# A change to a kernel

A Trainium2 kernel in raw Bass. Each change is traced through the code before it is run; then its result is given, and at the end why.

## The inputs

From the reference program:

~~~python
kernel_name = 'mk_conv_preact_d4_conv_nhwc32_r2_df3bb2'
~~~

The reference program's inputs, by name, type and shape:

~~~text
x: float32 [32, 32, 32, 32]
L0_conv_weight: float32 [1, 32, 32, 32, 32, 9]
L0_conv_bias_p: float32 [1, 32, 32, 32]
L0_conv_gamma: float32 [32]
L0_conv_beta: float32 [32]
L1_conv_weights: float32 [32, 32, 32, 32, 3, 3]
L2_conv_weight: float32 [1, 32, 32, 32, 32, 9]
L2_conv_bias_p: float32 [1, 32, 32, 32]
L2_conv_gamma: float32 [32]
L2_conv_beta: float32 [32]
L3_conv_weight: float32 [32, 32, 560, 32]
L3_conv_idx_a: int32 [496]
L3_conv_idx_b: int32 [496]
~~~

## The kernel

This version passes the check below. Parts that the changes do not touch are left out, as marked.

~~~python
from contextlib import ExitStack
import concourse.bass as bass
from concourse import mybir
F32 = mybir.dt.float32
F16 = mybir.dt.float16
BF16 = mybir.dt.bfloat16
I32 = mybir.dt.int32
ALU = mybir.AluOpType
ACT = mybir.ActivationFunctionType
X = mybir.AxisListType.X
P = 128
B = C = H = W = 32
G = 4
V = 32 // G
TAPS = 3
STATE = V * W * B
BLOCK = W * B
BLOCKS = 8
PIECES = 4
COLS = W // PIECES
CHUNKS = BLOCKS * PIECES
KINDS = 3
REACH = TAPS * C
CHUNK = KINDS * COLS * REACH
PIECE = COLS * B
ABS_DVE = 2048
SLOTS = 8
FIRST_SLOT = (0, 0, 4)
FRONT = 8
XSLOTS = 4
GN_COUNT = C * H * 2
BN_COUNT = B * H * W
GN_EPS = 1e-5
BN_EPS = 1e-5
HALF_SCALE = 1024.0
MASKS = 2
PAIRS = W * (W - 1) // 2
FEATS = 2 * W + PAIRS
PT = 4
TILED = PT * P
SQUARES = TILED - PAIRS
C4 = 4
NK = V * C // C4
POS = G * C4
FCOL = POS * B
PART = C * B
KPART = C // C4
GROUP = 4
NGROUP = NK // GROUP
WSLOTS = 4
WSTEP = PT * POS * W
HALF = GROUP // 2
GT = GROUP * PT
GCOLS = GROUP * C4 * B
OWN = HALF * C4 * W
ASLOTS = 2
BSLOTS = 4
FSLOTS = 8
LSLOTS = 3
TILES = NK * PT
PILED = 5
def build(nc, x, w_conv, bias, gamma_beta, w_pairs, w_own, mats, sel_rows, sel_index, split, out):
    ctx = ExitStack()
    with ctx:
        def sb(name, shape, dt):
            return ctx.enter_context(nc.sbuf_tensor(name, shape, dt))
        def sem(name):
            return ctx.enter_context(nc.semaphore(name))
        def sems(name, n):
            return [sem(f"{name}{i}") for i in range(n)]
        state_a = sb("state_a", [P, STATE + BLOCK], F32)
        state_b = sb("state_b", [P, STATE + BLOCK], F32)
# ... lines 73 to 85 left out
        MB = BLOCKS * B
# ... lines 87 to 98 left out
        rest = as_f32[:, CHUNK:CHUNK + PIECES * PIECE].rearrange("p (j n) -> p j n", j=PIECES)
        sq_row = as_f32[:, 3 * CHUNK // 2:3 * CHUNK // 2 + BLOCK].rearrange("p (h n) -> p h n", h=2)
        sq_out = stats[:, 0, :]
        sel_i = as_f32[:, 0:TILED].bitcast(I32)
        flat = wring.rearrange("p s n -> p (s n)")
        first = SLOTS // 2 * CHUNK
        wpairs = flat[:, first:first + WSLOTS * WSTEP].rearrange("p (s n) -> p s n", s=WSLOTS)
        own_w = flat[:, 0:4 * OWN].rearrange("p (h k n) -> p h k n", h=2, k=2)
        own_x, own_xsq = (flat[:, 4 * OWN + k * GCOLS:4 * OWN + (k + 1) * GCOLS] for k in range(2))
        first = 4 * OWN + 2 * GCOLS
        parts = flat[:, first:first + 4 * PART].bitcast(F16).rearrange("p (s g n) -> p s g n", s=2, g=G)
        flat16 = signs.rearrange("p s n -> p (s n)")
        hi_lo = flat16[:, 0:4 * PART].rearrange("p (s k n) -> p s k n", s=2, k=2)
        ring = flat16[:, 4 * PART:4 * PART + GROUP * FCOL].rearrange("p (s n) -> p s n", s=GROUP)
        feats = state_b[:, 0:FSLOTS * FCOL].rearrange("p (s n) -> p s n", s=FSLOTS)
        left = state_b[:, FSLOTS * FCOL:(FSLOTS + LSLOTS) * FCOL].rearrange("p (s n) -> p s n", s=LSLOTS)
        BESIDE = (FSLOTS + LSLOTS) * FCOL
        xn = state_b[:, BESIDE:BESIDE + 2 * PART].rearrange("p (s n) -> p s n", s=2)
        psum = ctx.enter_context(nc.psum_tensor("psum", [P, 8, 512], F32))
        x_in = sems("x_in", BLOCKS)
        consts_in = sem("consts_in")
        mats_in = sem("mats_in")
# ... lines 121 to 165 left out
        lo_split = sem("lo_split")
        squared = sem("squared")
        split_out = sems("split_out", V)
        parts_in = sems("parts_in", V)
        ring_made = sem("ring_made")
        pairs_in = sems("pairs_in", WSLOTS)
        own_in = sems("own_in", 2)
        own_copied = sem("own_copied")
        own_used = sem("own_used")
        gathered = sem("gathered")
        left_made = sem("left_made")
        feats_made = sem("feats_made")
        mixed = sem("mixed")
        result_made = sem("result_made")
        out_sem = sem("out_sem")
        block = ctx.enter_context(nc.Block())
        states = [(state_a, state_b), (state_a, state_b), (state_b, state_a)]
        def blk(t, m):
            return t[:, m * BLOCK:(m + 1) * BLOCK]
        def rows_of(t, e):
            return t[:, e * 512:(e + 1) * 512]
        def normed(layer, m, j):
            aux = states[layer][1]
            first = (m + 1) * BLOCK + j * PIECE
            return aux[:, first:first + PIECE]
        def at(e):
            return (e % 2, e // 2) if e < FRONT else divmod(e, PIECES)
        def order(m, j):
            return 2 * j + m if m < 2 else PIECES * m + j
        def needed(n):
            m, j = divmod(n, PIECES)
            return order(min(m + 1, BLOCKS - 1), j)
        def slot(layer, n):
            return (n + FIRST_SLOT[layer]) % (PIECES if layer == 1 else SLOTS)
        def loads(layer, n):
            if layer == 0:
                return n // SLOTS + 1
            if layer == 1:
                return CHUNKS // SLOTS + n // PIECES + 1
            early = CHUNKS // SLOTS + (CHUNKS // PIECES if slot(2, n) < PIECES else 0)
            return early + n // SLOTS + 1
        def wait_normed(eng, layer, e):
            if layer == 1 and e < FRONT:
                eng.wait_ge(front_made, FRONT + e + 1)
            else:
                eng.wait_ge(norm_made[layer], e + 1 - (FRONT if layer == 1 else 0))
        def normalise(eng, layer, e):
            m, j = at(e)
# ... lines 214 to 219 left out
            else:
                old, new = (t.rearrange("p (q t b) -> p q t b", t=2, b=B) for t in (old, new))
                m_op, r_op = (t[:, j * PIECE // 2:(j + 1) * PIECE // 2].rearrange("p (q b) -> p q b", b=B)
                              .unsqueeze(2).to_broadcast([P, COLS // 2, 2, B]) for t in (mean, rstd))
            return (lambda: eng.tensor_tensor(new, old, m_op, ALU.subtract)), (lambda: eng.tensor_tensor(new, new, r_op, ALU.mult))
        def halves(layer, e):
            m, j = at(e)
            return normed(layer, m, j).bitcast(F16).rearrange("p (k n) -> p k n", k=2)
        @block.sync
        def _(sp):
            def load_weights(layer, n):
                s = slot(layer, n)
                sp.dma_start(wring[:, s, :], w_conv[layer][n]).then_inc(w_in[s], 16)
            def load_pairs(k):
                sp.dma_start(wpairs[:, k % WSLOTS, :], w_pairs[k]).then_inc(pairs_in[k % WSLOTS], 16)
            def load_own(grp, half):
                sp.dma_start(own_w[:, half, :, :], w_own[grp, half]).then_inc(own_in[half], 16)
            def signed(n):
                sp.wait_ge(signs_made, n + 1)
                sp.wait_ge(abs_made, n + 1)
            for m in range(BLOCKS):
                sp.dma_start(blk(state_a, m), blk(x, m)).then_inc(x_in[m], 16)
            sp.dma_start(mats_sb[:, :, :], mats).then_inc(mats_in, 16)
            for n in range(CHUNKS):
                if n >= SLOTS:
                    signed(n - SLOTS)
                load_weights(0, n)
            for n in range(CHUNKS):
                if n < PIECES:
                    signed(CHUNKS - SLOTS + n)
                else:
                    sp.wait_ge(conv_done, CHUNKS + n - PIECES + 1)
                load_weights(1, n)
                if n >= CHUNKS // 2 and n % PIECES == 0:
# ... lines 254 to 256 left out
            for n in range(PIECES, CHUNKS):
                if n < SLOTS:
                    sp.wait_ge(conv_done, 2 * CHUNKS - SLOTS + n + 1)
                else:
                    signed(CHUNKS + n - SLOTS)
                load_weights(2, n)
            signed(2 * CHUNKS - PIECES - 1)
            for k in range(WSLOTS):
                load_pairs(k)
            signed(2 * CHUNKS - 1)
            for half in range(2):
                load_own(0, half)
            def put_split(i):
                sp.wait_ge(hi_split, i + 1)
                sp.wait_ge(lo_split, i + 1)
                sp.dma_start(split[i].rearrange("k p n -> p k n"), hi_lo[:, i % 2, :, :]).then_inc(split_out[i], 16)
            def get_parts(i):
                sp.wait_ge(split_out[i], 16)
                if i >= 2:
                    sp.wait_ge(ring_made, (i - 1) * KPART)
                for side in range(2):
                    for k in range(2):
                        first = (2 * side + k) * W
                        sp.dma_start(parts[first:first + W, i % 2, :, :],
                                     split[i, k].rearrange("(g w) n -> w g n", g=G)).then_inc(parts_in[i], 16)
            for i in range(2):
                put_split(i)
                get_parts(i)
            for k in range(NK):
                sp.wait_ge(mixed, PT * (k + 1))
                if k + WSLOTS < NK:
                    load_pairs(k + WSLOTS)
                grp, half = k // GROUP, k % GROUP // HALF
                if k % HALF == 0 and grp + 1 < NGROUP:
                    sp.wait_ge(own_used, 2 * grp + half + 1)
                    load_own(grp + 1, half)
                if k % (2 * GROUP) == 2 * GROUP - 1 and (grp + 3) // 2 < V:
                    put_split((grp + 3) // 2)
                if k % (2 * GROUP) == 0 and 2 <= grp // 2 + 1 < V:
                    get_parts(grp // 2 + 1)
                if k % HALF == 1 and k > HALF:
                    done = k // HALF
                    sp.wait_ge(result_made, 2 + done)
                    cols = slice((done - 1) * HALF * C4 * B, done * HALF * C4 * B)
                    sp.dma_start(out[:, cols], state_a[:, cols]).then_inc(out_sem, 16)
            sp.wait_ge(result_made, 2 + 2 * NGROUP)
            cols = slice((2 * NGROUP - 1) * HALF * C4 * B, 2 * NGROUP * HALF * C4 * B)
            sp.dma_start(out[:, cols], state_a[:, cols]).then_inc(out_sem, 16)
            sp.wait_ge(out_sem, 16 * 2 * NGROUP)
        @block.gpsimd
        def _(pool):
            for dst, src in [(sel_i, sel_index), (row_id[:, :], sel_rows), (gb_sb[:, :], gamma_beta),
                             (bias_sb[0][:, :], bias[0]), (bias_sb[1][:, :], bias[1])]:
                pool.dma_start(dst, src).then_inc(consts_in, 16)
            pool.memset(nothing, 0.0).then_inc(nothing_set, 1)
            centre = [0]
            def xn_of(layer, e, made):
                if layer != 1:
                    pool.wait_ge(norm_made[layer], e - XSLOTS + 1)
                sub, mul = normalise(pool, layer, e)
                sub().then_inc(centred, 1)
                centre[0] += 1
                pool.wait_ge(centred, centre[0])
                mul().then_inc(made, 1)
            def low_half(layer, e):
                pool.wait_ge(hi_made, CHUNKS * (layer // 2) + e + 1)
                hv = halves(layer, e)
                pool.tensor_tensor(hv[:, 1, :], xn_ring[:, e % XSLOTS, :], hv[:, 0, :], ALU.subtract).then_inc(norm_made[layer], 1)
            def copy_near(layer, n):
                m, j = divmod(n, PIECES)
                wait_normed(pool, layer, order(m, j))
                if n >= PIECES:
                    pool.wait_ge(conv_done, CHUNKS * layer + n - PIECES + 1)
                dst, src = near[:, j, :], normed(layer, m, j)
                if layer != 1:
                    dst, src = dst.bitcast(F16), src.bitcast(F16)
                pool.tensor_copy(dst, src).then_inc(near_made, 1)
            for layer in range(3):
                pool.wait_ge(gn_ready[layer], 1)
                ready = 0
                for n in range(CHUNKS):
                    upto = min(CHUNKS, needed(n) + 3)
                    for e in range(ready, upto):
                        if e >= FRONT:
                            xn_of(layer, e, norm_made[1] if layer == 1 else xn_made)
                        if layer != 1 and e:
                            low_half(layer, e - 1)
                        if layer != 1 and e == CHUNKS - 1:
                            low_half(layer, e)
                    ready = max(ready, upto)
                    copy_near(layer, n)
            def copy_ring(k):
                if k % (2 * GROUP) == 0:
                    pool.wait_ge(parts_in[k // GROUP // 2], 16 * 2 * 2)
                if k >= GROUP:
                    pool.wait_ge(gathered, (k - GROUP + 1) * PT)
                pool.tensor_copy(ring[:, k % GROUP, :].rearrange("p (g n) -> p g n", g=G),
                                 parts[:, k // KPART % 2, :, k % KPART * C4 * B:(k % KPART + 1) * C4 * B]).then_inc(ring_made, 1)
            def copy_own(grp):
                pool.wait_ge(part_made, grp // 2 + 1)
                if grp:
                    pool.wait_ge(own_used, 2 * grp)
                pool.tensor_copy(own_x, xn[:, grp // 2 % 2, grp % 2 * GCOLS:(grp % 2 + 1) * GCOLS]).then_inc(own_copied, 1)
            for i in range(1, PILED):
                pool.wait_ge(squares[3], i + 1)
                if i > 1:
                    pool.wait_ge(piled, i - 1)
                pool.tensor_tensor(blk(state_b, 0), blk(state_b, 0), blk(state_b, i), ALU.add).then_inc(piled, 1)
            m_op, r_op = (t[:, 0:B].unsqueeze(1).to_broadcast([P, C, B]) for t in (mean, rstd))
            def normalise_part(i):
                if i >= 2:
                    pool.wait_ge(squared, 2 * (i - 1))
                    pool.wait_ge(hi_split, i - 1)
                    pool.wait_ge(lo_split, i - 1)
                    pool.wait_ge(own_copied, 2 * (i - 1))
                dst, src = (t.rearrange("p (c b) -> p c b", b=B) for t in (xn[:, i % 2, :], state_a[:, i * PART:(i + 1) * PART]))
                pool.tensor_tensor(dst, src, m_op, ALU.subtract).then_inc(part_centred, 1)
                pool.wait_ge(part_centred, i)
                pool.tensor_tensor(dst, dst, r_op, ALU.mult).then_inc(part_made, 1)
            pool.wait_ge(part_made, 1)
            normalise_part(1)
            for grp in range(NGROUP):
                copy_ring(grp * GROUP)
                copy_ring(grp * GROUP + 1)
                copy_own(grp)
                if grp % 2 and grp // 2 + 2 < V:
                    normalise_part(grp // 2 + 2)
                copy_ring(grp * GROUP + 2)
                copy_ring(grp * GROUP + 3)
        CONSTS = 16 * 5
        @block.scalar
        def _(act):
            def take_root(out, inv, nth):
                act.wait_ge(inverse, nth)
                act.activation(out, inv, ACT.Sqrt).then_inc(root, 1)
            def square(layer):
                st, aux = states[layer]
                for m in range(BLOCKS):
                    if layer == 0:
                        act.wait_ge(x_in[m], 16)
                    else:
                        act.wait_ge(state_done[0], m + 1)
                    act.activation(blk(aux, m), blk(st, m), ACT.Square).then_inc(squares[layer], 1)
            def sign_of(layer, n):
                done = CHUNKS * (layer // 2) + n
                act.wait_ge(w_in[slot(layer, n)], 16 * loads(layer, n))
                if done:
                    act.wait_ge(signs_made, done)
                act.activation(unused[:, :], wring[:, slot(layer, n), ABS_DVE:], ACT.Abs, accum_out=abs_sums[:, CHUNKS + n:CHUNKS + n + 1])
                act.activation(signs[:, n % PIECES, :], wring[:, slot(layer, n), :], ACT.Sign).then_inc(signs_made, 1)
            def high_half(layer, e):
                if e < FRONT:
                    act.wait_ge(front_made, FRONT * layer + e + 1)
                else:
                    act.wait_ge(xn_made, (CHUNKS - FRONT) * (layer // 2) + e - FRONT + 1)
                act.activation(halves(layer, e)[:, 0, :], xn_ring[:, e % XSLOTS, :], ACT.Copy).then_inc(hi_made, 1)
            def load_beyond(layer, n):
                m, j = divmod(n, PIECES)
                wait_normed(act, layer, needed(n))
                for quad, other in ((0, m + 1), (G - 1, m - 1)):
                    q = slice(quad * C, (quad + 1) * C)
                    src = normed(layer, other, j)[q, :] if 0 <= other < BLOCKS else nothing[q, :]
                    act.dma_start(beyond[q, j, :], src).then_inc(beyond_in[j], 16)
            def used(layer, n):
                if n >= PIECES:
                    act.wait_ge(conv_done, CHUNKS * layer + n - PIECES + 1)
            def square_half(layer, e):
                m = layer // 2
                if e or m:
                    act.wait_ge(rows_squared, 2 * BLOCKS * m + e)
                act.wait_ge(bank_free[e % 2], 1 + BLOCKS * layer + e // 2 + 1)
                act.activation(sq_out, rows_of(states[layer][1], e), ACT.Square,
                               accum_out=square_sums[:, e:e + 1]).then_inc(rows_squared, 1)
            def square_row(e):
                act.wait_ge(bank_free[e % 2], 1 + BLOCKS + e // 2 + 1)
                if e >= 2:
                    act.wait_ge(row_summed, e - 1)
                act.activation(sq_row[:, e % 2, :], rows_of(state_b, e), ACT.Square).then_inc(row_squared, 1)
            act.wait_ge(nothing_set, 1)
            for layer in range(3):
# ... lines 437 to 486 left out
            for i in range(V):
                act.wait_ge(transposed, i + 1)
                act.activation(blk(state_b, i), blk(state_a, i), ACT.Square).then_inc(squares[3], 1)
            take_root(rstd[:, 0:B], tmp_a[:, 0:B], 6)
            def high(i):
                act.wait_ge(part_made, i + 1)
                if i >= 2:
                    act.wait_ge(split_out[i - 2], 16)
                act.activation(hi_lo[:, i % 2, 0, :], xn[:, i % 2, :], ACT.Copy, scale=HALF_SCALE).then_inc(hi_split, 1)
            def square_own(grp):
                act.wait_ge(part_made, grp // 2 + 1)
                if grp:
                    act.wait_ge(own_used, 2 * grp)
                act.activation(own_xsq, xn[:, grp // 2 % 2, grp % 2 * GCOLS:(grp % 2 + 1) * GCOLS],
                               ACT.Square).then_inc(squared, 1)
            high(0)
            square_own(0)
            high(1)
            for n in range(TILES):
                grp, t = n // GT, n % GT
                if t == GT // 2 + 3 and grp + 1 < NGROUP:
                    square_own(grp + 1)
                if t == GT // 2 + 5 and grp % 2 and grp // 2 + 2 < V:
                    high(grp // 2 + 2)
                act.wait_ge(gathered, n + 1)
                if n >= LSLOTS:
                    act.wait_ge(feats_made, n - LSLOTS + 1)
                act.activation(left[:, n % LSLOTS, :], psum[:, n % ASLOTS, :], ACT.Copy,
                               scale=1.0 / HALF_SCALE / HALF_SCALE).then_inc(left_made, 1)
        @block.vector
        def _(dve):
            chain = [0]
            def link(ins):
                chain[0] += 1
                ins.then_inc(dve_chain, 1)
                dve.wait_ge(dve_chain, chain[0])
            def inverse_root(out, var, tmp, eps, nth):
                link(dve.tensor_scalar(var, var, eps, None, ALU.add))
                dve.reciprocal(tmp, var).then_inc(inverse, 1)
                dve.wait_ge(root, nth)
                link(dve.tensor_tensor(tmp, out, out, ALU.mult))
                link(dve.tensor_tensor(tmp, tmp, var, ALU.mult))
                link(dve.tensor_scalar(tmp, tmp, -0.5, 1.5, ALU.mult, ALU.add))
                link(dve.tensor_tensor(out, out, tmp, ALU.mult))
            dve.memset(sc[:, :], 0.0).then_inc(bank_free[0], 1)
            dve.memset(abs_sums[:, :], 0.0).then_inc(sums_cleared, 1)
            dve.memset(row_sums[:, 0:1], 0.0).then_inc(bank_free[1], 1)
            dve.memset(row_sums[:, 1:2], 0.0).then_inc(result_made, 2)
            dve.wait_ge(consts_in, CONSTS)
            dve.tensor_scalar(sel[:, :], sel_i, row_id[:, 0:1], None, ALU.is_equal).then_inc(sel_made, 1)
            def sum_rows(side, src, m, layer):
                dve.tensor_reduce(red[:, side, m * B:(m + 1) * B], blk(src, m).rearrange("p (h b) -> p b h", b=B), X,
                                  ALU.add).then_inc(gn_red[layer], 1)
            for layer in range(3):
# ... lines 541 to 556 left out
                inverse_root(rs, tb, ta, GN_EPS, (1, 3, 4)[layer])
                dve.tensor_scalar(rs, rs, 1.0 if layer == 1 else HALF_SCALE, None, ALU.mult).then_inc(gn_ready[layer], 1)
                dve.wait_ge(gn_ready[layer], 1)
                for e in range(FRONT):
# ... lines 561 to 565 left out
                if layer == 1:
                    link(dve.memset(sums, 0.0))
                    link(dve.memset(sums_sq, 0.0))
                    for e in range(2 * BLOCKS):
# ... lines 570 to 572 left out
                        dve.transpose(rows_of(scratch, e).rearrange("p (w b) -> p w b", b=B),
                                      psum[:, h, :].rearrange("p (w o) -> p w o", o=C)).then_inc(bank_free[h], 1)
                        dve.wait_ge(bank_free[h], 1 + BLOCKS + m + 1)
                        link(dve.tensor_tensor(sums[:, cols], sums[:, cols], rows_of(scratch, e), ALU.add))
# ... lines 577 to 585 left out
                def evacuate(e):
                    m, h = divmod(e, 2)
                    raw = rows_of(scratch, e).rearrange("p (w b) -> p w b", b=B)
                    dve.wait_ge(conv_done, CHUNKS * layer + PIECES * m + 3 + h)
                    dve.transpose(raw, psum[:, h, :].rearrange("p (w o) -> p w o", o=C)).then_inc(bank_free[h], 1)
                    dve.wait_ge(bank_free[h], 1 + BLOCKS * layer + m + 1)
                    dve.tensor_reduce(row_sums[:, e * 16:(e + 1) * 16], raw, X, ALU.add).then_inc(rows_summed, 1)
                for n in range(CHUNKS):
# ... lines 594 to 596 left out
                    dve.tensor_reduce(abs_sums[:, n:n + 1], wring[:, slot(layer, n), 0:ABS_DVE],
                                      X, ALU.add, apply_absolute_value=True).then_inc(abs_made, 1)
                    if n % PIECES == 3:
                        evacuate(2 * (n // PIECES))
# ... lines 601 to 653 left out
            for side in range(2):
                dve.wait_ge(gn_acc[3] if side == 0 else gn_sums[3], 1)
                link(dve.tensor_reduce(red[:, side, 0:B], psum[:, 4 + side, :].rearrange("p (c b) -> p b c", b=B), X, ALU.add))
            mn, rs, ta, tb = (t[:, 0:B] for t in (mean, rstd, tmp_a, tmp_b))
# ... lines 658 to 663 left out
            link(dve.tensor_tensor(first, old, m_op, ALU.subtract))
            dve.tensor_tensor(first, first, r_op, ALU.mult).then_inc(part_made, 1)
            def low(i):
                dve.wait_ge(part_made, i + 1)
                dve.wait_ge(hi_split, i + 1)
                dve.scalar_tensor_tensor(hi_lo[:, i % 2, 1, :], xn[:, i % 2, :], HALF_SCALE, hi_lo[:, i % 2, 0, :],
                                         ALU.mult, ALU.subtract).then_inc(lo_split, 1)
            def add_result(half):
                dve.wait_ge(mixed, (half + 1) * HALF * PT)
                cols = slice(half * HALF * C4 * B, (half + 1) * HALF * C4 * B)
                dve.tensor_tensor(state_a[:, cols], psum[:, 6 + half % 2, 0:HALF * C4 * B], state_a[:, cols], ALU.add
                                  ).then_inc(result_made, 1)
            low(0)
            low(1)
            for n in range(TILES):
# ... lines 679 to 681 left out
                if n % (HALF * PT) == 3 and n > HALF * PT:
                    add_result(n // (HALF * PT) - 1)
                dve.wait_ge(left_made, n + 1)
                if n >= FSLOTS:
                    dve.wait_ge(mixed, n - FSLOTS + 1)
# ... lines 687 to 690 left out
        def _(pe):
            def conv(layer, it, j, started):
# ... lines 693 to 725 left out
                if not binary:
                    views = rest.rearrange("p j (q h b) -> p j q h b", q=2, b=B)
                    for q in range(2):
                        for g in range(G):
                            col = (2 * j + q) * P
                            last = pe.matmul(psum[g * B:(g + 1) * B, col // 512, col % 512:col % 512 + P], views[:, j, q, g, :],
                                             identity, start=False, stop=False, skip_group_check=True)
                last.then_inc(conv_done, 1)
            pe.wait_ge(mats_in, 16)
            for layer in range(3):
# ... lines 736 to 749 left out
                else:
                    pe.wait_ge(row_summed, 2 * BLOCKS)
                    for side, total in enumerate((sums, sums_sq)):
                        by_t = total.rearrange("p (q t b) -> p q t b", t=2, b=B)
                        for t in range(2):
                            last = pe.matmul(psum[:, 4 + side, :], everywhere, by_t[:, :, t, :], start=(t == 0), stop=(t == 1))
                last.then_inc(gn_sums[layer], 1)
                with pe.Fori(0, BLOCKS) as it:
                    started = set()
# ... lines 759 to 763 left out
                pe.wait_ge(abs_red[m], 1)
                pe.matmul(psum[:, 4, 0:1], everywhere, abs_sum[:, :], start=True, stop=True).then_inc(abs_total[m], 1)
                pe.wait_ge(bn_sums_in[m], 1)
                pe.matmul(psum[:, 4, 8:10], same_channel, sc[:, 2:4], start=True, stop=True).then_inc(bn_sums[m], 1)
                pe.wait_ge(relu_red[m], 1)
                pe.matmul(psum[:, 4, 24:25], everywhere, sc[:, 13:14], start=True, stop=True).then_inc(relu_total[m], 1)
            def squares_of(i):
                for h in range(2):
                    last = pe.matmul(psum[:, 5, :], same_pair, state_b[:, (2 * i + h) * 512:(2 * i + h + 1) * 512],
                                     start=(i == PILED and h == 0), stop=(i == 0 and h == 1))
                return last
            for i in range(V):
# ... lines 776 to 779 left out
                if i == V - 1:
                    last.then_inc(gn_acc[3], 1)
                if i > PILED:
                    pe.wait_ge(squares[3], i)
# ... lines 784 to 788 left out
            pe.wait_ge(sel_made, 1)
            def gather(j, t):
                if t % PT == 0:
                    pe.wait_ge(ring_made, j * GROUP + (t // PT + 1))
                for side in range(2):
                    half = slice(side * 2 * W, (side + 1) * 2 * W)
                    bank = (0, ASLOTS)[side] + t % (ASLOTS, BSLOTS)[side]
                    last = pe.matmul(psum[:, bank, :], sel[half, t % PT * P:(t % PT + 1) * P],
                                     ring[half, t // PT, :], start=True, stop=True)
                last.then_inc(gathered, 1)
            def own_terms(half):
                for k in range(2):
                    for c in range(HALF * C4):
                        n = half * HALF * C4 + c
                        for g in range(G):
                            q = slice(g * W, (g + 1) * W)
                            last = pe.matmul(psum[q, 6 + half, c * B:(c + 1) * B], own_w[q, half, k, c * W:(c + 1) * W],
                                             (own_x, own_xsq)[k][q, n * B:(n + 1) * B],
                                             start=(k == 0 and c == 0), stop=False, skip_group_check=True)
                last.then_inc(own_used, 1)
            def mix(j, t):
                s = t // PT
                if t % PT == 0:
                    pe.wait_ge(pairs_in[s], j * 16 + 16)
                pe.wait_ge(feats_made, j * GT + (t + 1))
                wt = wpairs[:, s, :].rearrange("p (t c g o) -> p t c g o", t=PT, c=C4, g=G)
                f = feats[:, t % FSLOTS, :].rearrange("p (g c b) -> p g c b", g=G, c=C4)
                for c in range(C4):
                    for g in range(G):
                        col = (s % HALF * C4 + c) * B
                        last = pe.matmul(psum[g * W:(g + 1) * W, 6 + s // HALF, col:col + B], wt[:, t % PT, c, g, :],
                                         f[:, g, c, :], start=False, stop=(t % (HALF * PT) == HALF * PT - 1),
                                         skip_group_check=True)
                last.then_inc(mixed, 1)
            def group(j, ahead):
                for t in range(GT):
                    if t == 0:
                        pe.wait_ge(own_copied, j + 1)
                        pe.wait_ge(squared, j + 1)
                    if t % (GT // 2) == 0:
                        pe.wait_ge(own_in[t // (GT // 2)], j * 16 + 16)
                        pe.wait_ge(result_made, j * 2 + (t // (GT // 2) + 1))
                    for n in range(t + ASLOTS, t + 2 * ASLOTS) if t % ASLOTS == 0 else ():
                        if n < GT or ahead:
                            pe.wait_ge(left_made, j * GT + (n - ASLOTS + 1))
                            if n < GT:
                                gather(j, n)
                            else:
                                gather(j + 1, n - GT)
                    if t % (GT // 2) == 0:
                        own_terms(t // (GT // 2))
                    mix(j, t)
            for t in range(ASLOTS):
                gather(0, t)
            with nc.Fori(0, NGROUP - 1, engines=bass.OrderedEngineSet([pe.engine]), head_slot={pe.engine: 0}) as j:
                group(j, True)
            group(NGROUP - 1, False)
def _chunks(np, w):
    m, j, q = (np.arange(n) for n in (BLOCKS, PIECES, G))
    row = np.zeros((BLOCKS, KINDS, G), int)
    tap = np.zeros((KINDS, G), int)
    for kind, quad, out_row, k in ((0, 0, 1, 0), (0, 1, 1, 1), (0, 2, 1, 2), (0, 3, 0, 0),
                                   (1, 0, 3, 2), (1, 1, 2, 0), (1, 2, 2, 1), (1, 3, 2, 2),
                                   (2, 0, 0, 1), (2, 1, 0, 2), (2, 2, 3, 0), (2, 3, 3, 1)):
        row[:, kind, quad] = PIECES * m + out_row
        tap[kind, quad] = k
    col = np.arange(W)[:, None] + np.arange(TAPS) - 1
    col_tap = np.broadcast_to(TAPS - 1 - np.arange(TAPS), (W, TAPS)).copy()
    col[0, 0], col_tap[0, 0] = 0, 0
    col[W - 1, TAPS - 1], col_tap[W - 1, TAPS - 1] = W - 1, TAPS - 1
    w = w[row, np.broadcast_to(tap, row.shape)]
    w = w[:, :, :, col, col_tap]
    w = w.reshape(BLOCKS, KINDS, G, PIECES, COLS, TAPS, C, C)
    return w.transpose(0, 3, 2, 6, 1, 4, 5, 7).reshape(CHUNKS, P, CHUNK)
def _rearranged(np, inputs):
    x = inputs["x"]
    xs = x.reshape(B, C, H, V, G).transpose(4, 1, 3, 2, 0).reshape(P, STATE)
    w0 = inputs["L0_conv_weight"].reshape(C, C, H, W, TAPS, TAPS).transpose(3, 5, 2, 4, 1, 0)
    w1 = inputs["L1_conv_weights"].transpose(0, 5, 1, 4, 3, 2)
    w2 = inputs["L2_conv_weight"].reshape(C, C, H, W, TAPS, TAPS).transpose(2, 4, 3, 5, 1, 0)
    w0, w1, w2 = (_chunks(np, w) for w in (w0, w1, w2))
    b0 = inputs["L0_conv_bias_p"].reshape(C, H, V, G).transpose(3, 0, 2, 1).reshape(P, BLOCKS * W)
    b2 = inputs["L2_conv_bias_p"].reshape(C, V, G, W).transpose(2, 0, 1, 3).reshape(P, BLOCKS * W)
    gb = np.stack([np.tile(inputs[n], G) for n in
                   ("L0_conv_gamma", "L0_conv_beta", "L2_conv_gamma", "L2_conv_beta")], axis=1)
    w3 = inputs["L3_conv_weight"].reshape(C // C4, C4, V, G, FEATS, W).transpose(0, 1, 3, 2, 4, 5)
    tiled = np.concatenate([w3[..., 2 * W:, :], w3[..., W:W + SQUARES, :]], axis=4).reshape(C // C4, C4, G, V, PT, P, W)
    pairs3 = tiled.transpose(3, 0, 5, 4, 1, 2, 6).reshape(NK, P, WSTEP)
    own3 = w3[..., :2 * W, :].reshape(C // C4 // GROUP, 2, HALF * C4, G, V, 2, W, W).copy()
    own3[:, :, :, :, :, 1, :SQUARES] = 0.0
    own3 = own3.transpose(4, 0, 1, 3, 6, 5, 2, 7).reshape(NGROUP, 2, P, 2 * OWN)
    p = np.arange(P)
    mats = np.stack([p[:, None] // (2 * C) == p // (2 * C), np.ones((P, P), bool), p[:, None] % C == p % C,
                     p[:, None] % C // 2 == p % C // 2, p[:, None] == p], axis=1).astype(np.float32)
    own = np.arange(SQUARES, dtype=np.int32)
    sides = [np.concatenate([inputs[n].astype(np.int32), own]) for n in ("L3_conv_idx_a", "L3_conv_idx_b")]
    index = np.repeat(np.stack(sides), 2 * W, axis=0)
    row = (np.arange(P) % W).astype(np.float32)[:, None]
    return {"x": xs, "w0": w0, "w1": w1, "w2": w2, "b0": b0, "b2": b2, "gb": gb, "pairs3": pairs3, "own3": own3,
            "mats": mats, "row": row, "index": index}
def kernel(**inputs):
    import numpy as np
    import concourse.bacc as bacc
    from concourse.bass_utils import run_bass_kernel_spmd as run
    arrays = {k: np.ascontiguousarray(v) for k, v in
              _rearranged(np, {k: np.asarray(v) for k, v in inputs.items()}).items()}
    nc = bacc.Bacc("TRN2", target_bir_lowering=False, num_devices=1)
    a = {k: nc.dram_tensor(f"in_{k}", v.shape, mybir.dt.from_np(v.dtype), kind="ExternalInput").ap()
         for k, v in arrays.items()}
    split = nc.dram_tensor("split", (V, 2, P, PART), F16, kind="Internal").ap()
    out = nc.dram_tensor("out_0", (P, STATE), F32, kind="ExternalOutput").ap()
    build(nc, a["x"], [a["w0"], a["w1"], a["w2"]], [a["b0"], a["b2"]], a["gb"], a["pairs3"], a["own3"], a["mats"],
          a["row"], a["index"], split, out)
    r = run(nc, [{f"in_{k}": v for k, v in arrays.items()}], core_ids=[0])
    got = r.results[0]["out_0"].reshape(G, W, V, C, B)
    return np.ascontiguousarray(got.transpose(4, 3, 2, 0, 1).reshape(B, C, H, W))
~~~

## The check

Each version is built for the chip and then run in the instruction-level simulator with its race detector on. The run must end, and the outputs must be finite and agree with the reference within bounds. A version can fail by a data race, a semaphore race, a deadlock, NaN or inf, wrong values, a read of memory that it has not written, or a refusal by the build. The simulator fills memory that was never written with NaN and refuses most reads of bytes that still belong to an earlier tile.

## Change 1, to the kernel above

~~~diff
--- before.py
+++ after.py
@@ -52,14 +52,16 @@
 HALF = GROUP // 2
 GT = GROUP * PT
 GCOLS = GROUP * C4 * B
-OWN = HALF * C4 * W
+OWN = G // 2 * C4 * W
+STEP = WSTEP + OWN
+HCOLS = HALF * C4 * B
 ASLOTS = 2
 BSLOTS = 4
 FSLOTS = 8
 LSLOTS = 3
 TILES = NK * PT
 PILED = 5
-def build(nc, x, w_conv, bias, gamma_beta, w_pairs, w_own, mats, sel_rows, sel_index, split, out):
+def build(nc, x, w_conv, bias, gamma_beta, w_pairs, mats, sel_rows, sel_index, split, out):
     ctx = ExitStack()
     with ctx:
         def sb(name, shape, dt):
@@ -102,10 +104,9 @@
         sel_i = as_f32[:, 0:TILED].bitcast(I32)
         flat = wring.rearrange("p s n -> p (s n)")
         first = SLOTS // 2 * CHUNK
-        wpairs = flat[:, first:first + WSLOTS * WSTEP].rearrange("p (s n) -> p s n", s=WSLOTS)
-        own_w = flat[:, 0:4 * OWN].rearrange("p (h k n) -> p h k n", h=2, k=2)
-        own_x, own_xsq = (flat[:, 4 * OWN + k * GCOLS:4 * OWN + (k + 1) * GCOLS] for k in range(2))
-        first = 4 * OWN + 2 * GCOLS
+        wsteps = flat[:, first:first + WSLOTS * STEP].rearrange("p (s n) -> p s n", s=WSLOTS)
+        own_x = flat[:, 0:2 * GCOLS].rearrange("p (u n) -> p u n", u=2)
+        first = 2 * GCOLS
         parts = flat[:, first:first + 4 * PART].bitcast(F16).rearrange("p (s g n) -> p s g n", s=2, g=G)
         flat16 = signs.rearrange("p s n -> p (s n)")
         hi_lo = flat16[:, 0:4 * PART].rearrange("p (s k n) -> p s k n", s=2, k=2)
@@ -169,7 +170,7 @@
         parts_in = sems("parts_in", V)
         ring_made = sem("ring_made")
         pairs_in = sems("pairs_in", WSLOTS)
-        own_in = sems("own_in", 2)
+        step_begun = sem("step_begun")
         own_copied = sem("own_copied")
         own_used = sem("own_used")
         gathered = sem("gathered")
@@ -231,9 +232,7 @@
                 s = slot(layer, n)
                 sp.dma_start(wring[:, s, :], w_conv[layer][n]).then_inc(w_in[s], 16)
             def load_pairs(k):
-                sp.dma_start(wpairs[:, k % WSLOTS, :], w_pairs[k]).then_inc(pairs_in[k % WSLOTS], 16)
-            def load_own(grp, half):
-                sp.dma_start(own_w[:, half, :, :], w_own[grp, half]).then_inc(own_in[half], 16)
+                sp.dma_start(wsteps[:, k % WSLOTS, :], w_pairs[k]).then_inc(pairs_in[k % WSLOTS], 16)
             def signed(n):
                 sp.wait_ge(signs_made, n + 1)
                 sp.wait_ge(abs_made, n + 1)
@@ -264,8 +263,6 @@
             for k in range(WSLOTS):
                 load_pairs(k)
             signed(2 * CHUNKS - 1)
-            for half in range(2):
-                load_own(0, half)
             def put_split(i):
                 sp.wait_ge(hi_split, i + 1)
                 sp.wait_ge(lo_split, i + 1)
@@ -286,10 +283,7 @@
                 sp.wait_ge(mixed, PT * (k + 1))
                 if k + WSLOTS < NK:
                     load_pairs(k + WSLOTS)
-                grp, half = k // GROUP, k % GROUP // HALF
-                if k % HALF == 0 and grp + 1 < NGROUP:
-                    sp.wait_ge(own_used, 2 * grp + half + 1)
-                    load_own(grp + 1, half)
+                grp = k // GROUP
                 if k % (2 * GROUP) == 2 * GROUP - 1 and (grp + 3) // 2 < V:
                     put_split((grp + 3) // 2)
                 if k % (2 * GROUP) == 0 and 2 <= grp // 2 + 1 < V:
@@ -346,17 +340,25 @@
                     ready = max(ready, upto)
                     copy_near(layer, n)
             def copy_ring(k):
-                if k % (2 * GROUP) == 0:
+                if k % (2 * GROUP) == 0 and k < NK:
                     pool.wait_ge(parts_in[k // GROUP // 2], 16 * 2 * 2)
                 if k >= GROUP:
                     pool.wait_ge(gathered, (k - GROUP + 1) * PT)
                 pool.tensor_copy(ring[:, k % GROUP, :].rearrange("p (g n) -> p g n", g=G),
                                  parts[:, k // KPART % 2, :, k % KPART * C4 * B:(k % KPART + 1) * C4 * B]).then_inc(ring_made, 1)
-            def copy_own(grp):
+            def copy_own(grp, half):
                 pool.wait_ge(part_made, grp // 2 + 1)
                 if grp:
-                    pool.wait_ge(own_used, 2 * grp)
-                pool.tensor_copy(own_x, xn[:, grp // 2 % 2, grp % 2 * GCOLS:(grp % 2 + 1) * GCOLS]).then_inc(own_copied, 1)
+                    pool.wait_ge(own_used, GROUP * (grp - 1) + HALF * (half + 1))
+                first = grp % 2 * GCOLS + half * HCOLS
+                pool.wait_ge(ring_made, grp * GROUP + HALF * (half + 1))
+                for g in range(G):
+                    q = g % 2 * 2 * W
+                    if g:
+                        pool.wait_ge(own_copied, (2 * grp + half) * G + g)
+                    pool.tensor_copy(own_x[q:q + W, g // 2, half * HCOLS:(half + 1) * HCOLS],
+                                     xn[g * W:(g + 1) * W, grp // 2 % 2, first:first + HCOLS]).then_inc(own_copied, 1)
+                pool.wait_ge(own_copied, (2 * grp + half + 1) * G)
             for i in range(1, PILED):
                 pool.wait_ge(squares[3], i + 1)
                 if i > 1:
@@ -365,10 +367,10 @@
             m_op, r_op = (t[:, 0:B].unsqueeze(1).to_broadcast([P, C, B]) for t in (mean, rstd))
             def normalise_part(i):
                 if i >= 2:
-                    pool.wait_ge(squared, 2 * (i - 1))
+                    pool.wait_ge(squared, 4 * G * (i - 1))
                     pool.wait_ge(hi_split, i - 1)
                     pool.wait_ge(lo_split, i - 1)
-                    pool.wait_ge(own_copied, 2 * (i - 1))
+                    pool.wait_ge(own_copied, 4 * G * (i - 1))
                 dst, src = (t.rearrange("p (c b) -> p c b", b=B) for t in (xn[:, i % 2, :], state_a[:, i * PART:(i + 1) * PART]))
                 pool.tensor_tensor(dst, src, m_op, ALU.subtract).then_inc(part_centred, 1)
                 pool.wait_ge(part_centred, i)
@@ -378,11 +380,13 @@
             for grp in range(NGROUP):
                 copy_ring(grp * GROUP)
                 copy_ring(grp * GROUP + 1)
-                copy_own(grp)
+                copy_own(grp, 0)
+                copy_ring(grp * GROUP + 2)
+                copy_ring(grp * GROUP + 3)
+                copy_own(grp, 1)
                 if grp % 2 and grp // 2 + 2 < V:
                     normalise_part(grp // 2 + 2)
-                copy_ring(grp * GROUP + 2)
-                copy_ring(grp * GROUP + 3)
+            copy_ring(NK)
         CONSTS = 16 * 5
         @block.scalar
         def _(act):
@@ -493,19 +497,24 @@
                 if i >= 2:
                     act.wait_ge(split_out[i - 2], 16)
                 act.activation(hi_lo[:, i % 2, 0, :], xn[:, i % 2, :], ACT.Copy, scale=HALF_SCALE).then_inc(hi_split, 1)
-            def square_own(grp):
+            def square_own(grp, half, g):
                 act.wait_ge(part_made, grp // 2 + 1)
                 if grp:
-                    act.wait_ge(own_used, 2 * grp)
-                act.activation(own_xsq, xn[:, grp // 2 % 2, grp % 2 * GCOLS:(grp % 2 + 1) * GCOLS],
-                               ACT.Square).then_inc(squared, 1)
+                    act.wait_ge(own_used, GROUP * (grp - 1) + HALF * (half + 1))
+                first = grp % 2 * GCOLS + half * HCOLS
+                q = g % 2 * 2 * W + W
+                act.activation(own_x[q:q + W, g // 2, half * HCOLS:(half + 1) * HCOLS],
+                               xn[g * W:(g + 1) * W, grp // 2 % 2, first:first + HCOLS], ACT.Square).then_inc(squared, 1)
             high(0)
-            square_own(0)
+            for g in range(G):
+                square_own(0, 0, g)
             high(1)
             for n in range(TILES):
                 grp, t = n // GT, n % GT
-                if t == GT // 2 + 3 and grp + 1 < NGROUP:
-                    square_own(grp + 1)
+                if 1 <= t <= G:
+                    square_own(grp, 1, t - 1)
+                if GT // 2 <= t < GT // 2 + G and grp + 1 < NGROUP:
+                    square_own(grp + 1, 0, t - GT // 2)
                 if t == GT // 2 + 5 and grp % 2 and grp // 2 + 2 < V:
                     high(grp // 2 + 2)
                 act.wait_ge(gathered, n + 1)
@@ -796,22 +805,21 @@
                     last = pe.matmul(psum[:, bank, :], sel[half, t % PT * P:(t % PT + 1) * P],
                                      ring[half, t // PT, :], start=True, stop=True)
                 last.then_inc(gathered, 1)
-            def own_terms(half):
-                for k in range(2):
-                    for c in range(HALF * C4):
-                        n = half * HALF * C4 + c
-                        for g in range(G):
-                            q = slice(g * W, (g + 1) * W)
-                            last = pe.matmul(psum[q, 6 + half, c * B:(c + 1) * B], own_w[q, half, k, c * W:(c + 1) * W],
-                                             (own_x, own_xsq)[k][q, n * B:(n + 1) * B],
-                                             start=(k == 0 and c == 0), stop=False, skip_group_check=True)
+            def own_terms(s):
+                w = wsteps[:, s, WSTEP:STEP].rearrange("p (u c o) -> p u c o", u=2, c=C4)
+                for c in range(C4):
+                    n = s * C4 + c
+                    col = (s % HALF * C4 + c) * B
+                    for g in range(G):
+                        q = slice(g % 2 * 2 * W, (g % 2 + 1) * 2 * W)
+                        last = pe.matmul(psum[g * W:(g + 1) * W, 6 + s // HALF, col:col + B], w[q, g // 2, c, :],
+                                         own_x[q, g // 2, n * B:(n + 1) * B],
+                                         start=(s % HALF == 0 and c == 0), stop=False, skip_group_check=True)
                 last.then_inc(own_used, 1)
             def mix(j, t):
                 s = t // PT
-                if t % PT == 0:
-                    pe.wait_ge(pairs_in[s], j * 16 + 16)
                 pe.wait_ge(feats_made, j * GT + (t + 1))
-                wt = wpairs[:, s, :].rearrange("p (t c g o) -> p t c g o", t=PT, c=C4, g=G)
+                wt = wsteps[:, s, 0:WSTEP].rearrange("p (t c g o) -> p t c g o", t=PT, c=C4, g=G)
                 f = feats[:, t % FSLOTS, :].rearrange("p (g c b) -> p g c b", g=G, c=C4)
                 for c in range(C4):
                     for g in range(G):
@@ -820,29 +828,28 @@
                                          f[:, g, c, :], start=False, stop=(t % (HALF * PT) == HALF * PT - 1),
                                          skip_group_check=True)
                 last.then_inc(mixed, 1)
-            def group(j, ahead):
+            def group(j):
                 for t in range(GT):
-                    if t == 0:
-                        pe.wait_ge(own_copied, j + 1)
-                        pe.wait_ge(squared, j + 1)
+                    for n in range(t + ASLOTS, t + 2 * ASLOTS) if t % ASLOTS == 0 else ():
+                        pe.wait_ge(left_made, j * GT + (n - ASLOTS + 1))
+                        if n < GT:
+                            gather(j, n)
+                        else:
+                            gather(j + 1, n - GT)
                     if t % (GT // 2) == 0:
-                        pe.wait_ge(own_in[t // (GT // 2)], j * 16 + 16)
-                        pe.wait_ge(result_made, j * 2 + (t // (GT // 2) + 1))
-                    for n in range(t + ASLOTS, t + 2 * ASLOTS) if t % ASLOTS == 0 else ():
-                        if n < GT or ahead:
-                            pe.wait_ge(left_made, j * GT + (n - ASLOTS + 1))
-                            if n < GT:
-                                gather(j, n)
-                            else:
-                                gather(j + 1, n - GT)
-                    if t % (GT // 2) == 0:
-                        own_terms(t // (GT // 2))
+                        half = t // (GT // 2)
+                        pe.wait_ge(own_copied, j * 2 * G + G * (half + 1))
+                        pe.wait_ge(squared, j * 2 * G + G * (half + 1))
+                        pe.wait_ge(result_made, j * 2 + (half + 1))
+                    if t % PT == 0:
+                        pe.wait_ge(pairs_in[t // PT], j * 16 + 16)
+                        pe.sem_inc(step_begun, 1)
+                        own_terms(t // PT)
                     mix(j, t)
             for t in range(ASLOTS):
                 gather(0, t)
-            with nc.Fori(0, NGROUP - 1, engines=bass.OrderedEngineSet([pe.engine]), head_slot={pe.engine: 0}) as j:
-                group(j, True)
-            group(NGROUP - 1, False)
+            with nc.Fori(0, NGROUP, engines=bass.OrderedEngineSet([pe.engine]), head_slot={pe.engine: 0}) as j:
+                group(j)
 def _chunks(np, w):
     m, j, q = (np.arange(n) for n in (BLOCKS, PIECES, G))
     row = np.zeros((BLOCKS, KINDS, G), int)
@@ -874,9 +881,10 @@
     w3 = inputs["L3_conv_weight"].reshape(C // C4, C4, V, G, FEATS, W).transpose(0, 1, 3, 2, 4, 5)
     tiled = np.concatenate([w3[..., 2 * W:, :], w3[..., W:W + SQUARES, :]], axis=4).reshape(C // C4, C4, G, V, PT, P, W)
     pairs3 = tiled.transpose(3, 0, 5, 4, 1, 2, 6).reshape(NK, P, WSTEP)
-    own3 = w3[..., :2 * W, :].reshape(C // C4 // GROUP, 2, HALF * C4, G, V, 2, W, W).copy()
+    own3 = w3[..., :2 * W, :].reshape(C // C4, C4, G // 2, 2, V, 2, W, W).copy()
     own3[:, :, :, :, :, 1, :SQUARES] = 0.0
-    own3 = own3.transpose(4, 0, 1, 3, 6, 5, 2, 7).reshape(NGROUP, 2, P, 2 * OWN)
+    own3 = own3.transpose(4, 0, 3, 5, 6, 2, 1, 7).reshape(NK, P, OWN)
+    pairs3 = np.concatenate([pairs3, own3], axis=2)
     p = np.arange(P)
     mats = np.stack([p[:, None] // (2 * C) == p // (2 * C), np.ones((P, P), bool), p[:, None] % C == p % C,
                      p[:, None] % C // 2 == p % C // 2, p[:, None] == p], axis=1).astype(np.float32)
@@ -884,7 +892,7 @@
     sides = [np.concatenate([inputs[n].astype(np.int32), own]) for n in ("L3_conv_idx_a", "L3_conv_idx_b")]
     index = np.repeat(np.stack(sides), 2 * W, axis=0)
     row = (np.arange(P) % W).astype(np.float32)[:, None]
-    return {"x": xs, "w0": w0, "w1": w1, "w2": w2, "b0": b0, "b2": b2, "gb": gb, "pairs3": pairs3, "own3": own3,
+    return {"x": xs, "w0": w0, "w1": w1, "w2": w2, "b0": b0, "b2": b2, "gb": gb, "pairs3": pairs3,
             "mats": mats, "row": row, "index": index}
 def kernel(**inputs):
     import numpy as np
@@ -897,7 +905,7 @@
          for k, v in arrays.items()}
     split = nc.dram_tensor("split", (V, 2, P, PART), F16, kind="Internal").ap()
     out = nc.dram_tensor("out_0", (P, STATE), F32, kind="ExternalOutput").ap()
-    build(nc, a["x"], [a["w0"], a["w1"], a["w2"]], [a["b0"], a["b2"]], a["gb"], a["pairs3"], a["own3"], a["mats"],
+    build(nc, a["x"], [a["w0"], a["w1"], a["w2"]], [a["b0"], a["b2"]], a["gb"], a["pairs3"], a["mats"],
           a["row"], a["index"], split, out)
     r = run(nc, [{f"in_{k}": v for k, v in arrays.items()}], core_ids=[0])
     got = r.results[0]["out_0"].reshape(G, W, V, C, B)
~~~

### Trace

1. Hunks in order.
 - Constants: OWN = 2·4·32 = 256, STEP = 2048+256 = 2304, HCOLS = 256. `w_own` leaves `build`.
 - Views of `wring`: `wsteps` replaces `wpairs`. `own_w` and `own_xsq` go. `own_x` is [P, 2, 512] at 0:1024, and `parts` starts at 1024.
 - Semaphores: `own_in` is dropped, `step_begun` added.
 - SP: `load_own` and its `own_used` wait go.
 - Pool: `copy_ring` is guarded for k = NK, `copy_own(grp, half)` makes four 32-partition copies, `normalise_part` has new counts and a later place, and `copy_ring(NK)` is added.
 - ACT: `square_own(grp, half, g)` runs at other tiles.
 - PE: `own_terms(s)` runs per step with K = 64, waits move, `sem_inc` is added, and Fori runs all 16 groups.
 - Host: own weights are appended to `pairs3`.

2. Space. CHUNK = 3·8·96 = 2304, so `wring` holds 18432 columns. `wsteps` takes 9216 + 4·2304 = 18432, exactly slots 4..7. `own_x` is 0..1023 and `parts` 1024..5119, clear of 9216. No allocation grows.

3. Does the first load overwrite layer 2 weights still being read? Layer 2 chunks 56..59 sit in slots (n+4)%8 = 4..7. `signed(2 * CHUNKS - PIECES - 1)` is signed(123) = layer 2 chunk 59, for both Sign and Abs. That covers the 1024 columns newly used at the tail too. For slots 0..3, `signed(2 * CHUNKS - 1)` remains ahead of the `parts` DMAs. Lines 87 to 98 are left out and could alias other views; nothing printed does.

4. Host layout. own3 axes are (block, c, u, parity, V, k, w, o). `transpose(4, 0, 3, 5, 6, 2, 1, 7)` gives partition = parity·64 + k·32 + w and free = (u c o), with g = 2u + parity. `own_terms` reads rows `g % 2 * 2 * W` for 64 rows and u = g//2. Pool puts xn of g at q = (g%2)·64, ACT its square at q+32. The k = 0 and k = 1 rows match these. The zeroing index still falls on axis 5 = 1, axis 6 :16. Row V·8+block equals pairs3's row.

5. Reuse of a weight slot. `load_pairs(k + WSLOTS)` follows `mixed >= PT*(k+1)`. `own_terms(s)` precedes mix of that step on PE, and the Trainium skill's TensorE page has matmuls completing in program order, so the last mix covers the own reads. `pairs_in[s] >= 16(j+1)` now precedes `own_terms`; the s-th semaphore gets one load per group, and the next is issued only after `mixed`. The removed `own_in` and SP `own_used` waits have no remaining buffer to protect.

6. PSUM accumulation in banks 6 and 7. `start` is true at s%2 == 0, c == 0, for each of the four g. The skill's PSUM page says it clears the bank in the written quadrant, so quadrants are independent. Step 1's columns 128..255 find clear bits: `own_terms(1)` overwrites there, then mix adds. Step 0's columns are not cleared again. `result_made >= 2j+half+1` with an initial 2 means the add of (j−1, half) is done; that add trails by half a group, so it can be met.

7. Does K = 64 with M = 32 make colliding row tiles? Quadrant g always gets row tile (g%2)·64 in `own_terms`; different row tiles in one bank go to different quadrants. Start partitions 0/64 and 0/32/64/96 are legal tile positions. Gather already uses K = 64, mix M = 32.

8. `own_x` overwriting. Step s reads columns s·128..s·128+127, so half 0 is steps 0 and 1. For grp = 1, half 0, the writers wait `own_used >= 2`; half 1 waits 4; grp = 15, half 1 waits 60. `own_used` rises once per step, so these are exactly the readers. Pool and ACT write disjoint 32-partition ranges. PE waits `own_copied` and `squared` >= 8j+4 and 8j+8, matching four increments per half.

9. Pool copies with shifted partitions, e.g. 32..63 to 64..95. The skill warns that a Pool instruction is no barrier between Q7 cores. Every copy after g = 0 waits `own_copied`, the half ends with a wait, and `ring_made` is awaited first. `part_made` covers xn. Whether Pool accepts a shifted output the Trainium skill does not say outright; the VectorE page's held model allows differing quadrants there. ACT writes to shifted partitions too. All starts are multiples of 32 and sizes 32.

10. `xn` reuse. `normalise_part(2)`, at the end of grp 1, waits 4·4·1 = 16 on `squared` and `own_copied`: groups 0 and 1 at eight each. i = 3 needs 32 (groups 0 to 3). The counts are exact.

11. Can these waits close a cycle? Pool at the end of grp 1 needs ACT's square at n = 20. ACT reaches it after left 19, needing gather 19 (PE group 1, t = 0, ring step 4, already copied) and feats_made 17. Nothing there needs part 2. ACT's high(2) at t = 13 then finds part 2. `low`'s place is in left-out lines but unchanged.
 Pool `copy_own(1, 0)` needs PE group 0 t = 4, after rings 0..3 were copied. `copy_own(1, 1)` needs t = 12, whose own operands come from `copy_own(0, 1)`. PE group 0 t = 14 needs ring_made 5, issued before `copy_own(1, 0)`. ACT at t = 8..11 needs own_terms(1) at PE t = 4, which needs left index 5 only. No cycle appears.

12. Last trip, j = 15, t = 14: n = 16, 17 call gather(16, 0) and (16, 1). ring_made must be 65; `copy_ring(NK)` gives it after gathered >= 244, which is ring step 60's readers finished. `k < NK` avoids `parts_in[8]`. It reads `parts` slot 0, filled by part 6. left_made waits are 255 and 256, and ACT makes 256. Banks 0, 1 are thereby free.
 Are banks 2, 3 free of feats 252, 253? mix(15, 13) already waited feats_made 254 on PE, so yes. Nobody reads these gathers.

13. `step_begun` receives 64 increments and no wait uses it; it cannot race a wait. Its builder call is unfamiliar but plain. Fori's bound 16 uses the same register expressions.

14. Weighing: the riskiest new access is the shifted `own_x` write by Pool and ACT, closed by `own_used` before and `own_copied`/`squared` after. Remaining doubt is operand legality for shifted partitions and unseen aliases. The forecast is that it passes.

Verdict before the run: it passes the check (chance of passing: 80 in 100).

### Result

The version passed the check. It also gave the right result on a Trainium2 chip.

## Why change 1 passed

A near version failed with a data race:

~~~text
RaceCondition: Serialization hazard (Pool instruction with Q7 core 2 reading SBUF partitions 32-47 then Pool instruction with Q7 core 0 reading SBUF partitions 32-47): the earlier instruction is Pool instruction #323 and engine Pool is only synchronized with Pool instructions through #320 when the current instruction issues; two Q7 cores both reading, or both writing, the same 16 SBUF partitions at the same time can corrupt data and hang the Pool engine (seen on trn2 hardware). Make the Pool engine wait for the earlier instruction's completion before it issues the current one.
Earlier instruction:
[cut]
~~~

From that version to this one:

~~~diff
--- before.py
+++ after.py
@@ -352,8 +352,12 @@
                     pool.wait_ge(own_used, GROUP * (grp - 1) + HALF * (half + 1))
                 first = grp % 2 * GCOLS + half * HCOLS
+                pool.wait_ge(ring_made, grp * GROUP + HALF * (half + 1))
                 for g in range(G):
                     q = g % 2 * 2 * W
+                    if g:
+                        pool.wait_ge(own_copied, (2 * grp + half) * G + g)
                     pool.tensor_copy(own_x[q:q + W, g // 2, half * HCOLS:(half + 1) * HCOLS],
                                      xn[g * W:(g + 1) * W, grp // 2 % 2, first:first + HCOLS]).then_inc(own_copied, 1)
+                pool.wait_ge(own_copied, (2 * grp + half + 1) * G)
             for i in range(1, PILED):
                 pool.wait_ge(squares[3], i + 1)
@@ -878,7 +882,7 @@
     tiled = np.concatenate([w3[..., 2 * W:, :], w3[..., W:W + SQUARES, :]], axis=4).reshape(C // C4, C4, G, V, PT, P, W)
     pairs3 = tiled.transpose(3, 0, 5, 4, 1, 2, 6).reshape(NK, P, WSTEP)
-    own3 = w3[..., :2 * W, :].reshape(C // C4, C4, V, G // 2, 2, 2, W, W).copy()
+    own3 = w3[..., :2 * W, :].reshape(C // C4, C4, G // 2, 2, V, 2, W, W).copy()
     own3[:, :, :, :, :, 1, :SQUARES] = 0.0
-    own3 = own3.transpose(2, 0, 4, 5, 6, 3, 1, 7).reshape(NK, P, OWN)
+    own3 = own3.transpose(4, 0, 3, 5, 6, 2, 1, 7).reshape(NK, P, OWN)
     pairs3 = np.concatenate([pairs3, own3], axis=2)
     p = np.arange(P)
~~~

The weak place is the four Pool copies in `copy_own`. The message counts Q7 cores from an operand's start partition: in `copy_ring`, starting at 0, core 2 reads partitions 32-47. In the g = 1 copy, `xn[g * W:(g + 1) * W, ...]` starts at 32, so core 0 reads them. Two cores both reading, or both writing, the same 16 partitions at once is a hazard, and consecutive Pool instructions do not order the cores.

`pool.wait_ge(ring_made, grp * GROUP + HALF * (half + 1))` prevents this. For group 0 it waits for 2, after `copy_ring(0)` and `copy_ring(1)`; half 1 waits for 4. The closing `pool.wait_ge(own_copied, (2 * grp + half + 1) * G)` keeps the next full-width Pool instruction from meeting a shifted copy.

The near version lacked these waits. The later instruction of its pair is a g = 1 copy, the only printed Pool read that starts at partition 32, and the earlier one is a full-width instruction before it. The message numbers that one #323, past the last synchronized #320, and the printed part does not say whether it is a `copy_ring` or the `mul` of `normalise_part(1)`. Before the change, one 128-partition copy started at 0, so each core kept its partitions. The rule comes from the message; the Trainium skill states only that consecutive Pool instructions are no barrier between cores.

The near version's other difference, an `own3` axis order with V before the `G // 2` axis, does not bear on the race; its numerical effect was not run.

The trace in hindsight. Step 9 decided it, quoting the `ring_made` and `own_copied` waits and the core hazard. Step 3 is false: "signed(123) = layer 2 chunk 59" and "chunks 56..59". CHUNKS is 8·4 = 32, so the call is `signed(59)`, which is layer 2 chunk 27, and chunks 24..27 sit in slots 4..7; the conclusion stands. The other counts hold: `own_used` 60, `squared` 16 and 32, `ring_made` 65, `gathered` 244. Step 3 names left-out lines 87 to 98; step 12's bank use by the `feats` lines also rests on left-out code. The pass and the chip run settle step 9's doubt about shifted partitions for Pool and ACT, and step 13's unfamiliar `sem_inc` call.

To carry over. When a full-width Pool copy is split into copies that start at other partitions, check that a semaphore wait separates them from neighbouring Pool instructions that map the same 16 partitions to another Q7 core, reads included.
